# A change to a kernel

A Trainium2 kernel in raw Bass. Each change is traced through the code before it is run; then its result is given, and at the end why.

## The inputs

The reference program's inputs, by name, type and shape:

~~~text
L0_attn_x: float32 [8, 1024, 256]
L0_attn_w_qkva: float32 [768, 256]
L0_attn_gamma: float32 [256]
L0_ffn_router_w: float32 [256, 8]
L0_ffn_w0_kernel: float32 [8, 256, 1368]
L0_ffn_w1_kernel: float32 [8, 256, 1368]
L0_ffn_wo_kernel: float32 [8, 1368, 256]
~~~

## The kernel

This version passes the check below. Parts that the changes do not touch are left out, as marked.

~~~python
from contextlib import ExitStack
import numpy as np
import concourse.bass as bass
from concourse import mybir
F32 = mybir.dt.float32
F32R = mybir.dt.float32r
BF16 = mybir.dt.bfloat16
I32 = mybir.dt.int32
ALU = mybir.AluOpType
ACT = mybir.ActivationFunctionType
AXX = mybir.AxisListType.X
P = 128
# ... lines 13 to 32 left out
class Chain:
# ... lines 34 to 36 left out
        self.turn, self.n = turn, done
    def link(self, instruction):
        self.n += 1
        instruction.then_inc(self.sem, 1)
        wait(self.eng, self.sem, self.turn, self.per, self.n)
    def end(self):
        assert self.n == self.per, (self.n, self.per)
def lines(ap):
    return ap.rearrange("p (i q c) -> p q i c", q=4, c=4)
def build(nc, x_in, w_qkva, gamma_in, router_in, w0_in, w1_in, wo_in, out):
    G, S, D = x_in.shape
    E, _, H = w0_in.shape
    CAP = (2 * S // E + 3) // 4 * 4
    KD = D // P
    TILES = S // P
    HT = TILES // 2
    T = HT * P
    NCH = 3 * D // P
    HC = -(-H // P)
    SHORT = 8
# ... lines 57 to 62 stand in the diff
    PW = D // NB
    GT1, GT2, EX1, TOK, SRC = range(5)
    ESLOTS = G * CAP
    NSLOT = E * ESLOTS
    FT = ESLOTS // T
    FJ = T // P
    NTOK = G * S
    UCOL = 2 * KD * P
    WCOL = UCOL + D
    STAGES = 4
    XSLOTS = 3
    XG = TILES * D
    LEAD = 96
    AHEAD = 12
    assert (G, KD, TILES, FT, T, FJ) == (8, 2, 8, 4, 512, 4) and E * 16 <= P
    assert HF == P // 2 and 0 < HR and GATE_REST + HR <= P
    slots = nc.dram_tensor("slots", [NSLOT + 4 * S, REC], F32, kind="Internal").ap()
    x2_rows = [nc.dram_tensor(f"x2_rows{t}", [2 * S + 1, D], F32, kind="Internal").ap() for t in range(FT)]
    out_rows = out.rearrange("g s c -> (g s) c")
    with ExitStack() as ctx:
        def sb(name, shape, dt=F32):
            return ctx.enter_context(nc.sbuf_tensor(name, shape, dt))
        def sem(name):
            return ctx.enter_context(nc.semaphore(name))
        xring = sb("xring", [P, XSLOTS * XG])
        rows2 = sb("rows2", [P, 2, FJ, D])
        rows = sb("rows", [P, 2, TILES, D])
        sb("lead", [P, LEAD])
        xn = sb("xn", [P, HT, D])
        def ahead(name):
            sb(name + "_lead", [P, P - AHEAD - 4])
            tile = sb(name, [P, 2 * KD * T + 8], F32R)[:, 4:4 + 2 * KD * T]
            sb(name + "_tail", [P, AHEAD - 4])
            return tile.rearrange("p (b k t) -> p b k t", b=2, k=KD)
        xThi = ahead("xThi")
        xTlo = ahead("xTlo")
        wThi = sb("wThi", [P, KD, 3 * D], F32R)
        wTlo = sb("wTlo", [P, KD, 3 * D], F32R)
        sig = sb("sig", [P, KD, T])
        y = sb("y", [P, 2, KD, T])
        z = sb("z", [P, 2, KD, T])
        x2nT = sb("x2nT", [P, KD, T])
        whi = sb("whi", [P, HC, UCOL], F32R)
# ... lines 106 to 111 stand in the diff
        before = sb("before", [P, P], BF16)
        ones = sb("ones", [P, P], BF16)
        router = sb("router", [P, KD, E])
        gamma = sb("gamma", [P, KD])
        halves = sb("halves", [P, 2, HT])
        rank = sb("rank", [P, E])
        dump = sb("dump", [P, 2, 2 * TILES])
        tokid = sb("tokid", [P, TILES])
        expert_no = sb("expert_no", [P, 1])
        st1 = sb("st1", [P, 2, HT, 6])
        mv1 = sb("mv1", [P, 2, HT, 2])
        ve1 = sb("ve1", [P, 2, HT])
        sc1 = sb("sc1", [P, 2, 2, HT])
        nb1 = sb("nb1", [P, 2, 2, HT])
        st2 = sb("st2", [P, 2, HT, 6])
        mv2 = sb("mv2", [P, 2, HT, 2])
        ve2 = sb("ve2", [P, 2, HT])
        sc2 = sb("sc2", [P, 2, HT])
        nb2 = sb("nb2", [P, 2, HT])
        mx = sb("mx", [P, TILES])
# ... lines 132 to 145 left out
        part = sb("part", [P, FJ, D])
        gsel = sb("gsel", [P, 2, FJ])
        gslot = sb("gslot", [P, 2, FJ])
        records = sb("records", [P, RING, TILES, REC])
        slot_records = sb("slot_records", [P, FT, FJ, REC])
        fill = sb("fill", [P, 2, FJ, REC])
        zero = sb("zero", [P, D // P])
        wraw = rows[:, 0].rearrange("p j c -> p (j c)")[:, 0:NCH * D].rearrange("p (c d) -> p c d", c=NCH)
        ysb = xring[:, 0:2 * FJ * D].rearrange("p (b j c) -> p b j c", b=2, j=FJ)
        gel = sig
        hf = y[:, 0]
        value_low, value = y[0:HF, 1, 0, :], y[0:HF, 1, 1, :]
        def columns(hc):
            return P if hc != SHORT else HS
        def first_column(hc):
            return hc * P - (P - HS if hc > SHORT else 0)
# ... lines 162 to 164 left out
        pieces = rows[:, 0].rearrange("p j c -> p (j c)").rearrange("p (b j s c) -> p b j s c", b=2, j=FJ, s=NB)
# ... lines 166 to 176 left out
        def in_drain(e, t):
            return e == 0 and t < 2
        KEPT = range(5, HC)
        SPARE = {5: 0, 6: 1, 7: 2}
        assert (HC, KEPT[-1], UCOL) == (11, 10, T)
        def final(e, t):
            return e == E - 1 and t == FT - 1
        def h_high(e, t, hc):
            if final(e, t) and hc in SPARE:
                return whi[:, SPARE[hc], :]
            return hhi[:, hc % 3, :]
        def h_low(e, t, hc):
            if final(e, t) and hc in SPARE:
                return wlo[:, SPARE[hc], :]
            return hlo[:, hc % 3, :]
# ... lines 192 to 194 left out
        def wq_part(w, n):
            return w[:, :, WQ_ORDER[n] * D:(WQ_ORDER[n] + 1) * D]
        def up_gate(e, t, hc):
            return bank[2] if (HC * t + hc) % 2 == 0 or in_drain(e, t) else bank[6]
        def up_value(e, t, hc):
            return bank[0] if e > 0 and (HC * t + hc) % 2 else bank[3]
        def y_half(e, t, j):
            if in_drain(e, t):
                return yb[j // 2][:, (j % 2) * D:(j % 2 + 1) * D]
            return yb[j][:, 0:D]
        def bank_user(e, t, hc):
            c = HC * t + hc
            return c - 1 if in_drain(e, t) or (e, t, hc) == (0, 2, 0) else c - 2
# ... lines 208 to 256 left out
        w_staged = [sem(f"w_staged{i}") for i in range(STAGES)]
        w_hi0 = sem("w_hi0")
        w_split0 = sem("w_split0")
        w_hi = sem("w_hi")
        w_split = sem("w_split")
        rows_loaded = [sem(f"rows_loaded{i}") for i in range(2)]
        rest_made = sem("rest_made")
# ... lines 264 to 277 left out
        h_lo = sem("h_lo")
        down = sem("down")
# ... lines 280 to 285 left out
        def xslot(g, h, j, n=1):
            at = (g.value % XSLOTS) * XG + (h * HT + j) * D
            return xring[:, bass.ds(at, n * D)]
# ... lines 289 to 296 left out
        def live(i, ahead):
            return 0 <= i.value + ahead < G
        def experts(eng, fn):
            for e in range(E):
                fn(e, e == E - 1)
        def weight_loads(sync, e, hc):
            n, at = columns(hc), first_column(hc)
            c = slice(at, at + n)
            s = hc % STAGES
            if hc == SHORT:
                order = "o (k p) h -> p (o k) h" if e == 0 else "o (p k) h -> p (o k) h"
                blocks = short_blocks(stage[:, s, 0:UCOL])
                for w, b, to, a, m in ((w0_in, 0, 0, 0, HF), (w1_in, 0, HF, HF, HR),
                                       (w0_in, 0, GATE_REST, HF, HR), (w1_in, KD, 0, 0, HF)):
                    sync.dma_start(blocks[:, b:b + KD, to:to + m],
                                   w[bass.ds(e, 1), :, at + a:at + a + m].rearrange(order, p=P)).then_inc(
                                       w_staged[s], 16)
            else:
                for k, w in enumerate((w0_in, w1_in)):
                    order = "o (k p) h -> p (o k) h" if e == 0 else "o (p k) h -> p (o k) h"
# ... lines 317 to 329 stand in the diff
        @block.sync
        def _(sync):
            def ring_half(g, h):
                at = (g.value % XSLOTS) * XG + h * HT * D
                return xring[:, bass.ds(at, HT * D)].rearrange("p (j c) -> p j c", j=HT)
            def load_x(g, h):
                if g.value >= XSLOTS:
                    wait(sync, x1_stored[h], g, 16, -16 * (XSLOTS - 1))
                    wait(sync, norm2, g, 2, -2 * XSLOTS + h + 1)
                wait(sync, x_loaded[h], g, 16, 0)
                sync.dma_start(
                    ring_half(g, h),
                    x_in[bass.ds(g.value, 1), h * T:(h + 1) * T, :].rearrange("o (j p) c -> p (o j) c", p=P),
                ).then_inc(x_loaded[h], 16)
            def store_x1(g, h):
                wait(sync, x1_done, g, 2, h + 1)
                wait(sync, x1_stored[h], g, 16, 0)
                sync.dma_start(
                    out[bass.ds(g.value, 1), h * T:(h + 1) * T, :].rearrange("o (j p) c -> p (o j) c", p=P),
                    ring_half(g, h),
                ).then_inc(x1_stored[h], 16)
            def first_weights(a, b):
                for hc in range(a, b):
                    sync.wait_ge(w_split0, chunk_before(hc) + 1)
                    weight_loads(sync, 0, hc)
            def store_x2(g, h):
                wait(sync, norm2, g, 2, h + 1)
                wait(sync, x2_stored[h], g, 16, 0)
                at = g.parity * S + h * T
                sync.dma_start(x2_rows[g.value // 2][at:at + T, :].rearrange("(j p) c -> p j c", p=P),
                               rows[:, g.parity, h * HT:(h + 1) * HT, :]).then_inc(x2_stored[h], 16)
            def empty_slots():
                tile_slots = slots[0:NSLOT, :].rearrange("(e t p j) c -> t p e (j c)", e=E, t=FT, j=FJ)
                for t in range(FT):
                    src = fill[:, t // 2, :, :].rearrange("p j c -> p (j c)")
                    sync.dma_start(tile_slots[t], src.unsqueeze(1).to_broadcast([P, E, FJ * REC])).then_inc(emptied, 16)
                    sync.dma_start(x2_rows[t][2 * S:2 * S + 1, :].rearrange("o (p c) -> p (o c)", p=P),
                                   zero[:, :]).then_inc(emptied, 16)
            def move_pieces(n):
                p = n % 2
                sync.wait_ge(rows_loaded[p], 16 * FJ * (n // 2 + 1))
# ... lines 371 to 385 left out
            for hc in range(STAGES):
# ... lines 387 to 397 left out
            def load_records(e, t):
# ... lines 399 to 404 left out
                src = slots[0:NSLOT, :].rearrange("(e s) c -> e s c", e=E)[bass.ds(e, 1), t * T:(t + 1) * T, :]
# ... lines 406 to 423 left out
            sync.wait_ge(w_split0, HC)
            def expert(e, last):
                for t in range(FT):
# ... lines 427 to 430 left out
                    if t == FT - 1 and not last:
                        for hc in range(HC):
                            sync.wait_ge(w_split, HC * e + HC + chunk_before(hc) + 1)
                            weight_loads(sync, e + 1, hc)
                            if hc == STAGES:
# ... lines 436 to 439 left out
            sync.wait_ge(added, 16 * FJ * FT * E)
        @block.gpsimd
        def _(pool):
# ... lines 443 to 456 left out
            pool.iota(fill[:, :, :, SRC].bitcast(I32), pattern=[[0, 2], [0, FJ]], base=2 * S, channel_multiplier=0)
# ... lines 458 to 460 left out
            pool.iota(fill[:, 0, :, TOK].bitcast(I32), pattern=[[1, FJ]], base=NTOK - T, channel_multiplier=FJ)
            pool.iota(fill[:, 1, :, TOK].bitcast(I32), pattern=[[1, FJ]], base=0,
                      channel_multiplier=FJ).then_inc(fill_made, 1)
# ... lines 464 to 487 left out
            def scatter(a, b):
                for n in range(a, b):
# ... lines 490 to 496 left out
                    for k in range(2):
                        pool.indirect_dma_start(
                            slots[:, :], bass.IndirectOffsetOnAxis(sloti[:, g.ring(RING), k, t:t + 1], 0),
                            records[:, g.ring(RING), t, :], None).then_inc(scattered[t // HT][g.parity], 16)
            def gather(e, t):
# ... lines 502 to 510 left out
                for j in range(FJ):
                    idx = slot_records[:, t, j, SRC:SRC + 1].bitcast(I32)
                    pool.indirect_dma_start(rows2[:, p, j, :], None, x2_rows[t][:, :],
                                            bass.IndirectOffsetOnAxis(idx, 0)).then_inc(rows_loaded[p], 16)
# ... lines 515 to 544 left out
            pool.wait_ge(rows_loaded[1], 16 * FJ)
# ... lines 546 to 550 left out
            def adds(e, t):
                for j in range(FJ):
                    pool.wait_ge(y_read, FT * FJ * e + FJ * t + j + 1 + FJ)
                    idx = slot_records[:, t, j, TOK:TOK + 1].bitcast(I32)
                    pool.indirect_dma_start(out_rows, bass.IndirectOffsetOnAxis(idx, 0),
                                            ysb[:, t % 2, j, :], None, compute_op=ALU.add).then_inc(added, 16)
                if not final(e, t):
                    pool.wait_ge(added, 16 * FJ * FT * e + 16 * FJ * (t + 1))
# ... lines 559 to 575 left out
        def _(act):
            act.sem_inc(y_read, FJ)
# ... lines 578 to 594 left out
            def split1(g, h):
                if g.value == 0:
                    act.wait_ge(consts_loaded, 32)
                wait(act, t1, g, 2, h + 1)
                for k in range(KD):
                    act.activation(xThi[:, h, k, :], tA[k][:, :], ACT.Copy, scale=gamma[:, k:k + 1]).then_inc(split_hi, 1)
            def normalise2(g, h):
                wait(act, fac2, g, 2, h + 1)
                wait(act, x2_stored[h], g, 16, -16)
                wait(act, t2, g, 2, h - 3)
                for j in range(HT):
                    last = act.activation(rows[:, g.parity, h * HT + j, :], xslot(g, h, j), ACT.Identity,
                                          bias=nb2[:, h, j:j + 1], scale=sc2[:, h, j:j + 1])
                last.then_inc(norm2, 1)
            def read_t2(g, h):
                wait(act, t2, g, 2, h + 1)
                wait(act, logits, g, 2, h)
                for k in range(KD):
                    act.activation(x2nT[:, k, :], tC[k][:, :], ACT.Copy).then_inc(x2nT_done, 1)
            def exponent(g):
                wait(act, shifted, g, 1, 1)
                act.activation(ex[:, :, :], dl[:, :, :], ACT.Exp).then_inc(exps, 1)
# ... lines 617 to 626 stand in the diff
                    act.activation(xThi[:, t % 2, k, :], tr[:, :], ACT.Copy).then_inc(fx_hi, 1)
                else:
                    act.wait_ge(turned, KD * FT * (e - 1) + KD * t + k + 1)
                    act.activation(xThi[:, t % 2, k, :], rowsT[:, k, :], ACT.Copy).then_inc(fx_hi, 1)
            def step(i):
                A, B, C, Dg = live(i, 1), live(i, 0), live(i, -1), live(i, -2)
                first = first_chunks.get(i.value, ())
                if i.value == -1:
                    normalise1(Turn(0), 0)
                    projection_weights(1)
                    split1(Turn(0), 0)
                    projection_weights(2)
                    normalise1(Turn(0), 1)
                    sigmoid(Turn(0), 0, 0)
                    first_weights(0)
                    return
                if B:
                    split1(i, 1)
                if B and i.value > 0:
                    sigmoid(i, 0, 0)
# ... lines 647 to 671 left out
                    normalise1(i.plus(1), 1)
                for hc in first:
                    first_weights(hc)
            pipeline(step)
            act.wait_ge(scan_done, 4 * G)
            def drain(t, hc):
                if (t, hc) == (0, 1):
                    exponent(before_last)
                if (t, hc) == (0, 7):
                    normalise2(last_group, 0)
                if (t, hc) == (0, 8):
                    read_t2(last_group, 0)
                if (t, hc) == (0, 9):
                    normalise2(last_group, 1)
                if (t, hc) == (0, 10):
                    read_t2(last_group, 1)
                if (t, hc) == (1, 1):
                    exponent(last_group)
            def next_weights(e, hc):
# ... lines 691 to 697 stand in the diff
                    for hc in range(HC):
                        n = columns(hc)
                        c = HC * t + hc
                        act.wait_ge(up0, HC * FT * e + c + 1)
                        if hc == SHORT:
                            act.activation(gel[0:HF, hc % 2, :], up_gate(e, t, hc)[0:HF, :], ACT.Gelu_apprx_tanh)
                            act.activation(gel[HF:n, hc % 2, :], up_gate(e, t, hc)[GATE_REST:GATE_REST + HR, :],
                                           ACT.Gelu_apprx_tanh).then_inc(gelu_done, 1)
                            act.wait_ge(up1, HC * FT * e + c + 1)
                            act.activation(value_low, up_value(e, t, hc)[HF:2 * HF, :], ACT.Copy).then_inc(low_copied, 1)
                        else:
                            act.activation(gel[0:n, hc % 2, :], up_gate(e, t, hc)[0:n, :],
                                           ACT.Gelu_apprx_tanh).then_inc(gelu_done, 1)
                        act.wait_ge(mul_done, HC * FT * e + c + 1 + FREE_MUL)
                        user = c - 3 if hc >= 3 else c - hc - HC + max(q for q in range(HC) if q % 3 == hc)
                        if final(e, t) and hc in KEPT:
# ... lines 714 to 719 stand in the diff
                        if e == 0:
                            drain(t, hc)
                        if fetch and hc >= 3:
                            next_weights(e, hc - 3)
                        if e > 0 and t == 0 and hc < 3:
                            next_weights(e - 1, HC - 3 + hc)
                    act.wait_ge(gate_done, FT * e + t + 1)
                    act.wait_ge(y_read, FJ * (FT * e + t + 1))
                    if final(e, t):
                        act.wait_ge(rows_free, FT * e + t + 1)
                    if (e, t) == (0, 0):
                        for h in range(2):
                            act.wait_ge(x1_stored[h], 16 * G)
                    for j in range(FJ):
                        if final(e, t):
                            act.wait_ge(final_rows, j + 1)
                        elif j == FJ - 1:
                            act.wait_ge(down, HC * FT * e + HC * (t + 1) + FREE_DOWN)
                        else:
                            filled = j // 2 * 2 + 2 if in_drain(e, t) else j + 1
                            act.wait_ge(rows_done, (FJ - 1) * (FT * e + t) + min(filled, FJ - 1))
                        if in_drain(e, t) or final(e, t):
                            if j == FJ // 2 and not final(e, t):
                                act.wait_ge(down, HC * FT * e + HC * (t + 1) + FREE_DOWN)
                            act.activation(ysb[:, t % 2, j, :], y_half(e, t, j), ACT.Copy,
                                           scale=gslot[:, t % 2, j:j + 1]).then_inc(y_read, 1)
                        else:
                            act.activation(part[:, j, :], yb[j][:, D:2 * D], ACT.Copy,
# ... lines 748 to 750 left out
        def _(dve):
            dve.sem_inc(w_split, HC)
# ... lines 753 to 756 left out
            MIN_VAR = LN_EPS * NORM_MIN ** 2 / D
# ... lines 758 to 771 left out
            def factors1(g):
                wait(dve, pow1, g, 1, 3)
                dve.scalar_tensor_tensor(out=nb1[:, g.parity], in0=mv1[:, :, :, 0], scalar=-1.0, in1=sc1[:, g.parity],
                                         op0=ALU.mult, op1=ALU.mult).then_inc(fac1, 1)
# ... lines 776 to 778 left out
            def factors_half(g, h):
                dve.wait_ge(pow1, 2 * g.value + h + 1)
                dve.scalar_tensor_tensor(out=nb1[:, g.parity, h, :], in0=mv1[:, h, :, 0], scalar=-1.0,
                                         in1=sc1[:, g.parity, h, :], op0=ALU.mult, op1=ALU.mult).then_inc(fac1, 1)
            def split1(g, h, k):
                wait(dve, split_hi, g, 4, 2 * h + k + 1)
                dve.scalar_tensor_tensor(out=xTlo[:, h, k, :], in0=tA[k][:, :], scalar=gamma[:, k:k + 1],
                                         in1=xThi[:, h, k, :].bitcast(F32), op0=ALU.mult,
                                         op1=ALU.subtract).then_inc(split_lo, 1)
            def scan(g, h, ch):
# ... lines 789 to 791 left out
                dve.tensor_tensor_scan(y[:, h, ch, :], sig[:, ch, :], pkv[:, :],
                                       0.0 if h == 0 else y[:, 0, ch, T - 1:T], ALU.mult, ALU.add).then_inc(scan_done, 1)
            def outputs(g, h, ch):
# ... lines 795 to 798 left out
                dve.tensor_tensor(z[:, h, ch, :], pq[:, :], y[:, h, ch, :], ALU.mult).then_inc(z_done, 1)
            def residual(g, h, m):
                wait(dve, back, g, 2, h + 1)
                at = xslot(g, h, 2 * m, 2)
                ins = dve.tensor_tensor(at, at, tC[m][:, :], ALU.add)
# ... lines 804 to 819 left out
            def factors2(g, h):
                wait(dve, pow2, g, 2, h + 1)
                dve.scalar_tensor_tensor(out=nb2[:, h, :], in0=mv2[:, h, :, 0], scalar=-1.0, in1=sc2[:, h, :],
                                         op0=ALU.mult, op1=ALU.mult).then_inc(fac2, 1)
# ... lines 824 to 833 left out
            def choice(g, n):
# ... lines 835 to 843 left out
                elif n == 1:
                    dve.tensor_tensor(dl[:, :, :], lg3, over_experts(mx[:, :]), ALU.subtract).then_inc(shifted, 1)
# ... lines 846 to 849 left out
                elif n == 4:
                    dve.tensor_tensor(raw[:, :, :], ex[:, :, :], over_experts(rs[:, :]), ALU.mult).then_inc(choose_chain, 1)
# ... lines 852 to 856 left out
                elif n in (7, 13):
                    dve.tensor_tensor(dl[:, :, :], eq[:, :, :], ranks, ALU.mult).then_inc(choose_chain, 1)
# ... lines 859 to 863 left out
                elif n == 10:
                    dve.scalar_tensor_tensor(out=flat(ex[:, :, :]), in0=flat(first_mask), scalar=0.0,
                                             in1=flat(raw[:, :, :]), op0=ALU.is_equal,
                                             op1=ALU.mult).then_inc(choose_chain, 1)
# ... lines 868 to 873 left out
            def placing(g, n):
# ... lines 875 to 879 left out
                elif n == 1:
                    dve.tensor_tensor(pos[:, 0, :, :], cum[:, 0, 0:TILES, :], first_mask, ALU.mult)
# ... lines 882 to 886 left out
                elif n == 3:
                    wait(dve, cum_read, g, 1, 1)
                    dve.tensor_tensor(pos[:, 1, :, :], pos[:, 1, :, :], second_mask, ALU.mult).then_inc(place_chain, 1)
# ... lines 890 to 893 left out
                elif n == 5:
# ... lines 895 to 897 left out
                    dve.scalar_tensor_tensor(out=row_gates, in0=psel[:, :, :], scalar=float(CAP), in1=gate[:, :, :],
                                             op0=ALU.is_lt, op1=ALU.mult).then_inc(place_chain, 1)
                elif n == 6:
                    dve.scalar_tensor_tensor(out=slotf[:, :, :], in0=top[:, :, :], scalar=-float(ESLOTS),
                                             in1=psel[:, :, :], op0=ALU.mult, op1=ALU.add).then_inc(place_chain, 1)
                elif n == 7:
                    wait(dve, place_chain, g, 7, 5)
                    dve.scalar_tensor_tensor(out=slotf[:, :, :].rearrange("p k t -> p (k t)"),
                                             in0=slotf[:, :, :].rearrange("p k t -> p (k t)"),
                                             scalar=float(E * ESLOTS + g.value * CAP), in1=dump[:, g.parity],
                                             op0=ALU.add, op1=ALU.subtract).then_inc(place_chain, 1)
                elif n == 8:
                    wait(dve, place_chain, g, 7, 6)
                    dve.scalar_tensor_tensor(out=slotf[:, :, :], in0=row_gates, scalar=0.0, in1=slotf[:, :, :],
                                             op0=ALU.not_equal, op1=ALU.mult).then_inc(place_chain, 1)
# ... lines 913 to 916 left out
                elif n == 10:
                    dve.tensor_scalar(row[:, :, EX1], top[:, 0, :], -1.0, float(E), ALU.mult, ALU.add)
# ... lines 919 to 921 left out
            def projection_weights(n):
# ... lines 923 to 928 left out
                dve.tensor_tensor(wq_part(wTlo, n), wq_raw(n), wq_part(wThi, n).bitcast(F32),
                                  ALU.subtract).then_inc(wq_lo, 1)
            def gates(e, t):
                dve.wait_ge(records_loaded[t], 16 * (e + 1))
                record = slot_records[:, t]
                dve.scalar_tensor_tensor(out=gsel[:, 0, :], in0=record[:, :, EX1], scalar=expert_no[:, :],
                                         in1=record[:, :, GT1], op0=ALU.is_equal, op1=ALU.mult)
                in_gate.begin(Turn(e), t)
                in_gate.link(dve.scalar_tensor_tensor(out=gsel[:, 1, :], in0=record[:, :, EX1],
                                                      scalar=expert_no[:, :], in1=record[:, :, GT2],
                                                      op0=ALU.not_equal, op1=ALU.mult))
                dve.tensor_tensor(gslot[:, t % 2, :], gsel[:, 0, :], gsel[:, 1, :], ALU.add).then_inc(gate_done, 1)
            def prepare(e, t, k):
                p = t % 2
                dve.wait_ge(fx_hi, KD * FT * e + KD * t + k + 1)
                dve.tensor_tensor(xTlo[:, p, k, :], tr[:, :] if e == 0 else rowsT[:, k, :],
                                  xThi[:, p, k, :].bitcast(F32), ALU.subtract).then_inc(fx_lo, 1)
            def turn_rows(e, t, k):
                n, p = FT * e + t, t % 2
# ... lines 948 to 953 stand in the diff
                                  ALU.subtract)
                if hc == SHORT:
                    high = short_blocks(whi[:, hc, :])[:, KD:2 * KD]
                    raw_value = short_blocks(stage[:, hc % STAGES, 0:UCOL])[:, KD:2 * KD]
                    dve.tensor_tensor(high[:, :, HF:2 * HF], raw_value[:, :, 0:HF], high[:, :, 0:HF].bitcast(F32),
                                      ALU.subtract)
# ... lines 960 to 967 stand in the diff
                variance_half(Turn(0), 0)
                factors_half(Turn(0), 0)
                projection_weights(0)
                statistics1(Turn(0), 1)
                spread1(Turn(0), 1)
                variance_half(Turn(0), 1)
                dve.wait_ge(consts_loaded, 32)
                for k in range(KD):
                    split1(Turn(0), 0, k)
                factors_half(Turn(0), 1)
                projection_weights(1)
                projection_weights(2)
                statistics1(Turn(1), 0)
                spread1(Turn(1), 0)
                variance_half(Turn(1), 0)
            def step(i):
                S, A, B, C, Dg = (live(i, n) for n in (2, 1, 0, -1, -2))
                first, ahead, back1, back2 = i.plus(2), i.plus(1), i.plus(-1), i.plus(-2)
                if C:
# ... lines 987 to 1124 left out
                    place(before_last, 0, 4)
                if (t, hc) == (0, 10):
                    place(before_last, 4, 12)
                if (t, hc) == (1, 0):
                    choose(last_group, 0, 2)
                if (t, hc) == (1, 2):
                    choose(last_group, 2, 9)
                if (t, hc) == (1, 3):
                    choose(last_group, 9, 16)
                if (t, hc) == (1, 5):
                    place(last_group, 0, 4)
                if (t, hc) == (1, 6):
                    place(last_group, 4, 12)
            def rows_out(e, t):
                dve.wait_ge(rows_free, FT * e + t + 1)
                for j in range(FJ):
                    dve.wait_ge(part_done, FJ * (FT * e + t - 2) + j + 1)
                    dve.scalar_tensor_tensor(out=ysb[:, t % 2, j, :], in0=y_half(e, t, j),
                                             scalar=gslot[:, t % 2, j:j + 1], in1=part[:, j, :],
                                             op0=ALU.mult, op1=ALU.add).then_inc(y_read, 1)
# ... lines 1145 to 1152 stand in the diff
                    for hc in range(HC):
                        n = columns(hc)
# ... lines 1155 to 1162 stand in the diff
                            dve.tensor_tensor(value, up_value(e, t, hc)[0:HF, :], value_low,
                                              ALU.add).then_inc(value_made, 1)
                            dve.wait_ge(value_made, FT * e + t + 1)
                            dve.tensor_tensor(hf[0:HF, hc % 2, :], value, gel[0:HF, hc % 2, :],
                                              ALU.mult).then_inc(mul_done, 1)
                        else:
# ... lines 1169 to 1176 stand in the diff
                            turn_rows(*divmod(FT * e + t + 1, FT), TURN.index(hc))
                        if hc == PREPARE[0] and t < FT - 1:
                            gates(e, t + 1)
                        elif hc == PREPARE[0] and not last:
                            in_gate.begin(Turn(e), FT)
                            in_gate.link(dve.tensor_scalar(expert_no[:, :], expert_no[:, :], 1.0, None, ALU.add))
                            gates(e + 1, 0)
                        if hc in PREPARE and (t < FT - 1 or not last):
                            prepare(*(e, t + 1) if t < FT - 1 else (e + 1, 0), PREPARE.index(hc))
                        if fetch and hc >= 3:
                            next_weights(e, hc - 3)
                        if e > 0 and t == 0 and hc < 3:
                            next_weights(e - 1, HC - 3 + hc)
                    if not (in_drain(e, t) or final(e, t)):
                        rows_out(e, t)
            experts(dve, expert)
        @block.tensor
        def _(pe):
            pe.sem_inc(down, FREE_DOWN)
            pe.wait_ge(consts_made, 1)
            PARTS = ((0, 0), (0, 1), (1, 0))
            PROJECTED = ((0, 0), (1, 0), (0, 1))
            def third(g, h, ch, part):
                n = 2 * h + ch
                if (g.value, n) == (0, 0):
                    pe.wait_ge(wq_lo, ("kv", "a", "q").index(part) + 1)
                if (g.value, n, part) == (0, 0, "kv"):
# ... lines 1204 to 1209 left out
                if part == "a":
                    wait(pe, sig_done, g, 4, n)
                    project(pa, 2, h, ch).then_inc(a_done, 1)
                elif part == "kv":
# ... lines 1214 to 1218 left out
            def project(dst, which, h, ch, parts=(0, 3)):
                cols = slice((which * KD + ch) * P, (which * KD + ch + 1) * P)
                for m in range(*parts):
                    wp, xp = PROJECTED[m]
                    for k in range(KD):
                        last = pe.matmul(lines(dst[:, :]), (wThi, wTlo)[wp][:, k, cols],
                                         lines((xThi, xTlo)[xp][:, h, k, :]),
# ... lines 1226 to 1239 left out
            def transpose_back(g, h):
# ... lines 1241 to 1245 left out
                for j in range(HT):
                    for k in range(KD):
                        at = (j % 2) * D + k * P
                        last = pe.transpose(tC[j // 2][:, at:at + P], z[:, h, k, j * P:(j + 1) * P], ident[:, :])
# ... lines 1250 to 1260 left out
            def route(g, h):
# ... lines 1262 to 1265 left out
                for j in range(HT):
                    for k in range(KD):
                        at = (h * HT + j) * E
                        last = pe.matmul(lg[:, at:at + E], x2nT[:, k, j * P:(j + 1) * P], router[:, k, :],
                                         start=k == 0, stop=k == KD - 1)
                last.then_inc(logits, 1)
            def count(g):
                wait(pe, masks, g, 1, 1)
                pe.matmul(cum, before[:, :], mask[:, :, :, :], start=True, stop=False)
                for t in range(TILES):
                    rest = TILES - t
                    last = pe.matmul(cum[:, :, t + 1:TILES + 1, :], ones[:, :],
                                     mask[:, :, t:t + 1, :].to_broadcast([P, 2, rest, E]),
# ... lines 1279 to 1287 left out
            def prepare(e, t, k):
# ... lines 1289 to 1291 left out
                if k == 0:
                    pe.wait_ge(rows_loaded[p], 16 * FJ * (t // 2 + 1))
                else:
                    pe.wait_ge(fx_lo, KD * FT * e + KD * t + k)
                for j in range(FJ):
# ... lines 1297 to 1363 left out
            pe.wait_ge(w_split0, HC)
            def up_chunk(e, t, hc):
                c = HC * t + hc
                if t == 0:
                    pe.wait_ge(w_split, HC * e + hc + 1)
# ... lines 1369 to 1371 left out
                if user in range(SHORT, HC * FT, HC):
                    pe.wait_ge(rest_made, FT * e + user // HC + 1)
# ... lines 1374 to 1379 left out
                n = P if hc != SHORT else GATE_REST + HR
                for m, (wp, xp) in enumerate(PARTS):
                    for k in range(KD):
                        at = k * P
                        last = pe.matmul(lines(up_gate(e, t, hc)[0:n, :]), (whi, wlo)[wp][:, hc, at:at + n],
                                         lines((xThi, xTlo)[xp][:, t % 2, k, :]),
                                         start=m == 0 and k == 0, stop=m == 2 and k == KD - 1)
                last.then_inc(up0, 1)
                if (e, t, hc) == (0, 0, 0):
                    pe.wait_ge(scan_done, 4 * G)
                else:
                    pe.wait_ge(mul_done, HC * FT * e + c + FREE_MUL - (1 if e > 1 or (e, c > 1) == (1, True) else 0))
                if hc == SHORT:
                    for xp, n in ((0, 2 * HF), (1, HF)):
                        for k in range(KD):
                            at = (KD + k) * P
                            last = pe.matmul(lines(up_value(e, t, hc)[0:n, :]), whi[:, hc, at:at + n],
                                             lines((xThi, xTlo)[xp][:, t % 2, k, :]),
                                             start=xp == 0 and k == 0, stop=xp == 1 and k == KD - 1,
                                             skip_group_check=True)
                    last.then_inc(up1, 1)
                    return
                for m, (wp, xp) in enumerate(PARTS):
                    for k in range(KD):
                        at = (KD + k) * P
                        last = pe.matmul(lines(up_value(e, t, hc)[:, :]), (whi, wlo)[wp][:, hc, at:at + P],
# ... lines 1406 to 1412 stand in the diff
                if in_drain(e, t) or final(e, t):
                    pe.matmul(lines(y_half(e, t, j)), high, lines(wo[0:n, hc, 0, :]),
                              start=hc == 0 and (final(e, t) or j % 2 == 0), stop=False, skip_group_check=True)
                    pe.matmul(lines(y_half(e, t, j)), high, lines(wo[0:n, hc, 1, :]),
                              start=False, stop=False, skip_group_check=True)
                else:
                    pe.matmul(lines(yb[j][:, :]), high, lines(wo[0:n, hc, :, :].rearrange("p s c -> p (s c)")),
                              start=hc == 0, stop=end, skip_group_check=True)
                return pe.matmul(lines(y_half(e, t, j)), low, lines(wo[0:n, hc, 0, :]),
                                 start=False, stop=end, skip_group_check=True)
            def down_chunk(e, t, hc):
                pe.wait_ge(h_lo, HC * FT * e + HC * t + hc + 1)
                if hc == 0:
                    pe.wait_ge(y_read, FT * FJ * e + FJ * t + FJ)
                if (e, t, hc) == (0, 0, 0):
# ... lines 1428 to 1433 stand in the diff
                        last.then_inc(rows_done, 1)
                last.then_inc(down, 1)
            def down_rows():
                e, t = E - 1, FT - 1
                done = HC * FT * e + HC * t
                pe.wait_ge(h_lo, done + HC - 1)
                for j, chunks in ((0, KEPT[:-1]), (1, KEPT[:2])):
                    for hc in chunks:
                        down_block(e, t, hc, j)
                pe.wait_ge(h_lo, done + HC)
                for j, chunks in enumerate((KEPT[-1:], KEPT[2:], KEPT, KEPT)):
                    for hc in chunks:
                        last = down_block(e, t, hc, j)
                    last.then_inc(final_rows, 1)
            def expert(e, last):
                for t in range(FT):
                    for hc in range(HC):
                        up_chunk(e, t, hc)
                        if hc in PREPARE and (t < FT - 1 or not last):
                            prepare(*(e, t + 1) if t < FT - 1 else (e + 1, 0), PREPARE.index(hc))
                        if e == 0:
                            drain(t, hc)
                        if hc >= 2 and not (final(e, t) and hc - 2 in KEPT):
                            down_chunk(e, t, hc - 2)
                    if final(e, t):
# ... lines 1459 to 1481 left out
~~~

## The check

Each version is built for the chip and then run in the instruction-level simulator with its race detector on. The run must end, and the outputs must be finite and agree with the reference within bounds. A version can fail by a data race, a semaphore race, a deadlock, NaN or inf, wrong values, a read of memory that it has not written, or a refusal by the build. The simulator fills memory that was never written with NaN and refuses most reads of bytes that still belong to an earlier tile.

## Change 1, to the kernel above

~~~diff
--- before.py
+++ after.py
@@ -57,6 +57,8 @@
     HS = H - (HC - 1) * P
     HF, HR = HS // 32 * 32, HS % 32
     GATE_REST = HF + 32
+    LOW, REST = HF, HF + 32
+    assert REST == (T // P - 1) * 32
     REC = 8
     RING = 4
     NB = P // 32
@@ -106,6 +108,8 @@
         wlo = sb("wlo", [P, HC, UCOL], F32R)
         wo = sb("wo", [P, HC, 2, D], F32R)
         stage = sb("stage", [P, STAGES, WCOL])
+        wo_rest = sb("wo_rest", [P, D], F32R)
+        h_rest = sb("h_rest", [P, P], F32R)
         hhi = sb("hhi", [P, 3, T], F32R)
         hlo = sb("hlo", [P, 3, T], F32R)
         ident = sb("ident", [P, P])
@@ -317,13 +321,15 @@
                     src = w[bass.ds(e, 1), :, c].rearrange(order, p=P)
                     dst = stage[:, s, k * KD * P:(k + 1) * KD * P].rearrange("p (k h) -> p k h", k=KD)[:, :, 0:n]
                     sync.dma_start(dst, src).then_inc(w_staged[s], 16)
-            sync.dma_start(stage[0:n, s, 2 * KD * P:WCOL],
-                           wo_in[bass.ds(e, 1), c, :].rearrange("o h m -> h (o m)")).then_inc(w_staged[s], 16)
+            for to, a, m in ((0, 0, HF), (LOW, 0, 32), (REST, HF, HR)) if hc == SHORT else ((0, 0, n),):
+                sync.dma_start(stage[to:to + m, s, UCOL:WCOL],
+                               wo_in[bass.ds(e, 1), at + a:at + a + m, :].rearrange("o h m -> h (o m)")).then_inc(
+                                   w_staged[s], 16)
         first_chunks = {-1: (0,), 0: (1, 2), 1: (3, 4), 2: (5, 6), 3: (7,), 4: (8,), 5: (9,), 6: (10,)}
         assert HC == 11
         def staged(eng, e, hc):
             s = hc % STAGES
-            loads = [5 if c == SHORT else 3 for c in range(s, HC, STAGES)]
+            loads = [7 if c == SHORT else 3 for c in range(s, HC, STAGES)]
             eng.wait_ge(w_staged[s], 16 * (sum(loads) * e + sum(loads[:hc // STAGES + 1])))
         def chunk_before(hc):
             return hc - STAGES if hc >= STAGES else max(c for c in range(HC) if c % STAGES == hc) - HC
@@ -617,10 +623,18 @@
             def projection_weights(n):
                 act.wait_ge(wq_t, n + 1)
                 act.activation(wq_part(wThi, n), wq_raw(n), ACT.Copy).then_inc(wq_hi, 1)
+            def high_out_weights(hc):
+                raw_out = stage[:, hc % STAGES, UCOL:WCOL]
+                if hc != SHORT:
+                    return act.activation(wo[:, hc, 0, :], raw_out, ACT.Copy)
+                n = REST + HR
+                act.activation(wo[0:n, hc, 0, :], raw_out[0:n, :], ACT.Copy)
+                act.activation(wo[LOW:REST, hc, 1, :], raw_out[32:HF, :], ACT.Copy)
+                return act.activation(wo[REST:n, hc, 1, :], raw_out[REST:n, :], ACT.Copy)
             def first_weights(hc):
                 staged(act, 0, hc)
                 act.activation(whi[:, hc, :], stage[:, hc % STAGES, 0:UCOL], ACT.Copy)
-                act.activation(wo[:, hc, 0, :], stage[:, hc % STAGES, UCOL:WCOL], ACT.Copy).then_inc(w_hi0, 1)
+                high_out_weights(hc).then_inc(w_hi0, 1)
             def prepare(e, t, k):
                 if e == 0:
                     act.wait_ge(ft, KD * t + k + 1)
@@ -691,7 +705,7 @@
                 staged(act, e + 1, hc)
                 act.wait_ge(down, HC * FT * e + HC * (FT - 1) + hc + 1 + FREE_DOWN)
                 act.activation(whi[:, hc, :], stage[:, hc % STAGES, 0:UCOL], ACT.Copy)
-                act.activation(wo[:, hc, 0, :], stage[:, hc % STAGES, UCOL:WCOL], ACT.Copy).then_inc(w_hi, 1)
+                high_out_weights(hc).then_inc(w_hi, 1)
             def expert(e, last):
                 for t in range(FT):
                     fetch = t == FT - 1 and not last
@@ -714,6 +728,12 @@
                             user = c - 6
                         if not (final(e, t) and hc in SPARE):
                             act.wait_ge(down, HC * FT * e + user + 1 + FREE_DOWN)
+                        if hc == SHORT:
+                            for j in range(FJ):
+                                act.activation(h_rest[32 * j:32 * j + HR, :],
+                                               hf[REST:REST + HR, hc % 2, j * P:(j + 1) * P], ACT.Copy)
+                            act.activation(h_low(e, t, hc)[0:HF, :], hf[0:HF, hc % 2, :], ACT.Copy)
+                            n = REST + HR
                         act.activation(h_high(e, t, hc)[0:n, :], hf[0:n, hc % 2, :], ACT.Copy).then_inc(h_hi, 1)
                         if hc in PREPARE and (t < FT - 1 or not last):
                             prepare(*(e, t + 1) if t < FT - 1 else (e + 1, 0), PREPARE.index(hc))
@@ -948,6 +968,14 @@
                 dve.wait_ge(pieces_moved[p], moved(n))
                 blocks = pieces[:, p].rearrange("p j s c -> p (j s c)").rearrange("p (n i k) -> p k n i", i=32, k=KD)
                 dve.transpose(rowsT[:, k, :].rearrange("p (n i) -> p n i", i=32), blocks[:, k]).then_inc(turned, 1)
+            def low_out_weights(hc):
+                raw_out, high = stage[:, hc % STAGES, UCOL:WCOL], wo[:, hc, 0, :].bitcast(F32)
+                if hc != SHORT:
+                    return dve.tensor_tensor(wo[:, hc, 1, :], raw_out, high, ALU.subtract)
+                rest = slice(REST, REST + HR)
+                for j in range(FJ):
+                    dve.tensor_tensor(wo_rest[32 * j:32 * j + HR, :], raw_out[rest, :], high[rest, :], ALU.subtract)
+                return dve.tensor_tensor(wo[0:HF, hc, 1, :], raw_out[0:HF, :], high[0:HF, :], ALU.subtract)
             def low_weights(hc):
                 n = UCOL if hc != SHORT else KD * P
                 dve.tensor_tensor(wlo[:, hc, 0:n], stage[:, hc % STAGES, 0:n], whi[:, hc, 0:n].bitcast(F32),
@@ -960,8 +988,7 @@
             def first_weights(hc):
                 dve.wait_ge(w_hi0, hc + 1)
                 low_weights(hc)
-                dve.tensor_tensor(wo[:, hc, 1, :], stage[:, hc % STAGES, UCOL:WCOL], wo[:, hc, 0, :].bitcast(F32),
-                                   ALU.subtract).then_inc(w_split0, 1)
+                low_out_weights(hc).then_inc(w_split0, 1)
             def first_steps():
                 statistics1(Turn(0), 0)
                 spread1(Turn(0), 0)
@@ -1145,8 +1172,7 @@
             def next_weights(e, hc):
                 dve.wait_ge(w_hi, HC * e + hc + 1)
                 low_weights(hc)
-                dve.tensor_tensor(wo[:, hc, 1, :], stage[:, hc % STAGES, UCOL:WCOL], wo[:, hc, 0, :].bitcast(F32),
-                                  ALU.subtract).then_inc(w_split, 1)
+                low_out_weights(hc).then_inc(w_split, 1)
             def expert(e, last):
                 for t in range(FT):
                     fetch = t == FT - 1 and not last
@@ -1155,8 +1181,8 @@
                         c = HC * t + hc
                         dve.wait_ge(gelu_done, HC * FT * e + c + 1)
                         if hc == SHORT:
-                            dve.tensor_tensor(hf[HF:n, hc % 2, :], up_gate(e, t, hc)[HF:n, :], gel[HF:n, hc % 2, :],
-                                              ALU.mult).then_inc(rest_made, 1)
+                            dve.tensor_tensor(hf[REST:REST + HR, hc % 2, :], up_gate(e, t, hc)[HF:n, :],
+                                              gel[HF:n, hc % 2, :], ALU.mult).then_inc(rest_made, 1)
                         dve.wait_ge(up1, HC * FT * e + c + 1)
                         if hc == SHORT:
                             dve.wait_ge(low_copied, FT * e + t + 1)
@@ -1169,8 +1195,16 @@
                             dve.tensor_tensor(hf[0:n, hc % 2, :], up_value(e, t, hc)[0:n, :], gel[0:n, hc % 2, :],
                                               ALU.mult).then_inc(mul_done, 1)
                         dve.wait_ge(h_hi, HC * FT * e + c + 1)
-                        dve.tensor_tensor(h_low(e, t, hc)[0:n, :], hf[0:n, hc % 2, :], h_high(e, t, hc)[0:n, :].bitcast(F32),
-                                          ALU.subtract).then_inc(h_lo, 1)
+                        high, low = h_high(e, t, hc), h_low(e, t, hc)
+                        if hc == SHORT:
+                            for to, a, m in ((low[LOW:REST], 32, 32), (low[REST:REST + HR], REST, HR),
+                                             (high[LOW:REST], 0, 32)):
+                                last = dve.tensor_tensor(to, hf[a:a + m, hc % 2, :], high[a:a + m].bitcast(F32),
+                                                         ALU.subtract)
+                            last.then_inc(h_lo, 1)
+                        else:
+                            dve.tensor_tensor(low[0:n, :], hf[0:n, hc % 2, :], high[0:n, :].bitcast(F32),
+                                              ALU.subtract).then_inc(h_lo, 1)
                         if e == 0:
                             drain(t, hc)
                         if hc in TURN and FT <= FT * e + t + 1 < E * FT:
@@ -1406,7 +1440,23 @@
                                          lines((xThi, xTlo)[xp][:, t % 2, k, :]),
                                          start=m == 0 and k == 0, stop=m == 2 and k == KD - 1)
                 last.then_inc(up1, 1)
+            def down_rest(e, t, j):
+                if in_drain(e, t) or final(e, t):
+                    rest, high = slice(REST, REST + HR), h_high(e, t, SHORT)[REST:REST + HR, j * P:(j + 1) * P]
+                else:
+                    rest, high = slice(32 * j, 32 * j + HR), h_rest[32 * j:32 * j + HR, :]
+                return pe.matmul(lines(y_half(e, t, j)), high, lines(wo_rest[rest, :]), start=False, stop=False,
+                                 skip_group_check=True)
+            def down_short(e, t, j):
+                n = REST + HR
+                for h, part in ((h_high, 0), (h_low, 1)):
+                    last = pe.matmul(lines(y_half(e, t, j)), h(e, t, SHORT)[0:n, j * P:(j + 1) * P],
+                                     lines(wo[0:n, SHORT, part, :]), start=False, stop=False, skip_group_check=True)
+                return last
             def down_block(e, t, hc, j):
+                if hc == SHORT:
+                    down_short(e, t, j)
+                    return down_rest(e, t, j)
                 n = columns(hc)
                 high, low = (h(e, t, hc)[0:n, j * P:(j + 1) * P] for h in (h_high, h_low))
                 end = hc == HC - 1
@@ -1428,6 +1478,13 @@
                     pe.wait_ge(z_done, 4 * G)
                 if (e, t, hc) == (0, 2, 0):
                     pe.wait_ge(cum_read, G)
+                if hc == SHORT and not (in_drain(e, t) or final(e, t)):
+                    for j in range(FJ):
+                        down_short(e, t, j)
+                    for j in range(FJ):
+                        last = down_rest(e, t, j)
+                    last.then_inc(down, 1)
+                    return
                 for j in range(FJ):
                     last = down_block(e, t, hc, j)
                     if hc == HC - 1 and j < FJ - 1:
~~~

### Trace

1. Hunks in order.
- `LOW, REST = HF, HF + 32`, with an assertion on REST.
- New SBUF tiles `wo_rest` [128,256] and `h_rest` [128,128], both F32R.
- The output-weight load of chunk 8 becomes three DMAs on `w_staged[0]`, and its load count goes from 5 to 7.
- ACT: `high_out_weights` writes `wo[:, 8, 0]` and part of `wo[:, 8, 1]`, in both weight paths.
- ACT, chunk 8: four copies into `h_rest`, one into `h_low[0:HF]`, and `h_high[0:n]` with n = REST+HR.
- DVE: `low_out_weights` writes `wo_rest` and `wo[0:HF, 8, 1]`, in both weight paths.
- DVE, chunk 8: the rest product lands at `hf[REST:]`; three subtractions replace one.
- PE: `down_rest` and `down_short`, with a separate loop in `down_chunk`; banks `yb`.

2. Constants. `HF == P // 2` gives HF = 64, so LOW = 64 and REST = 96. T//P - 1 = 3 and 3·32 = 96, so the assertion holds. G·CAP/512 = 4 fixes CAP = 256 and hence E = 8. HR is below 32, so REST+HR is at most 127. SHORT is 8, in stage slot 0.

3. Space. The growth is 1024 + 512 = 1536 bytes per partition. Visible tiles before the change:
- xring 24576, rows2 8192, rows 16384, lead 384, xn 4096: 53632.
- xThi and xTlo with borders 17408, wThi and wTlo 12288, sig 4096, y and z 16384, x2nT 4096: 107904 so far.
- whi, wlo, wo 67584; stage 12288; hhi, hlo 12288; ident, before, ones 1024: 201088.
- router to mx 1100, part 4096, gsel and gslot 64, records 1024, slot_records 512, fill 256, zero 8: 208148.

Against about 208 KiB, about 4,700 bytes remain, or about 3,100 after the growth. They must hold the tiles of left-out lines 132 to 145. The names used in the printed choice and placing code (ex, dl, raw, eq at 256 each, pos 512, sloti 256, and small ones) come to roughly 2.3 KB. It probably fits, but the total cannot be formed exactly; this stays a small risk.

4. Loads. For hc = 8, `at` = 1024. DMA one puts rows 1024..1087 at partitions 0..63, DMA two 1024..1055 at 64..95, DMA three 1088 upward at 96..96+HR. Does the wait count match? Four weight DMAs plus three make 7; `loads` for s = 0 is [3,3,7]. The wait for e = 0, hc = 8 is 16·13 = 208; for e = 1, hc = 0 it is 256. Each reload first waits for the split of the previous user of its slot, so only one chunk is in flight per semaphore and each threshold means everything landed. The conditional iterable ends in `((0, 0, n),)`, a one-element tuple, which is right.

5. Is any stage row read unwritten? ACT reads `raw_out[0:n]` with n = 96+HR, exactly the rows the three DMAs cover. `raw_out[32:HF]` lies inside. Closed.

6. Algebra, writing h, l for high and low of hf and W, w for those of the weights.
- `wo[:, 8, 0]`: W(0..63), W(0..31), W(rest).
- `wo[:, 8, 1]`: w(0..63) from DVE, W(32..63) from ACT, W(rest) from ACT.
- `h_high`: h(0..63), then DVE's `(high[LOW:REST], 0, 32)` gives l(0..31), then h(rest).
- `h_low`: h(0..63) by ACT, l(32..63), l(rest).

Product 0 gives hW(0..63) + lW(0..31) + hW(rest). Product 1 gives hw(0..63) + lW(32..63) + lW(rest). `down_rest` adds h(rest)·w(rest). All three terms occur once per row. In ordinary passes other chunks put hw in columns D:2D and the two halves are summed at the end with the same `gslot`; putting chunk 8's whole sum in 0:D leaves the total unchanged.

7. The rest product. `up_gate[HF:n]` holds the value rest (w1 block at HF), and gel[HF:n] is gelu of the gate rest. The output goes to hf rows 96 upward. One input is PSUM, one SBUF, both starting at 64; legal. Does ACT see it? ACT waits for `mul_done`, which DVE increments after a later product; DVE waits on `value_made` in between, and its queue is FIFO by the Trainium skill's PSUM page.

8. ACT copies `hf[0:n]` including rows 64..95, which chunk 8 no longer writes. Are these written? hc % 2 = 0, so chunk 6 of the same pass wrote all 128 rows of `hf[:, 0]`: finite, and ordered by an earlier `mul_done`. The stale copy lands in `high[64:96]`; DVE overwrites it after `dve.wait_ge(h_hi, ...)`. PE reads after `h_lo`, incremented on the third subtraction. Closed.

9. WAR on the high and low tiles. ACT now writes `h_low[0:64]` itself. Slot 8%3 = 2 was last read by chunk 5, user = c-3, and ACT waits on `down` for it before these copies. In the final pass 5 sits in `SPARE`, so the slot's last reader is chunk 2, c-6, matching `user = c - 6`. DVE's writes to low rows 64.. follow `h_hi`, hence that wait. hf is next written at chunk 10 by DVE, after its `h_hi` wait.

10. `h_rest` reuse. Its last reader is chunk 8 one pass earlier, c-11. Waiting for `down` of c-3 or c-6 covers it. All four blocks are written before `h_hi`, so PE's `h_lo` wait covers the read. In drain and final passes PE uses `h_high[96:]` instead, with `wo_rest[96:]`.

11. `wo_rest` reuse. DVE writes it in `low_out_weights(8)` after `w_hi`; ACT raised `w_hi` only after `down` counted chunk 8 of pass FT-1. `down` on that chunk is attached to the last `down_rest`. PE's read in the next expert follows its `w_split` wait at t == 0, hc = 8, and the increment is on the last DVE instruction, after the four blocks. In expert 0, `pe.wait_ge(w_split0, HC)` covers it. The same chain covers ACT's new write to `wo[LOW:, 8, 1]`.

12. Operand partitions. DVE pairs of SBUF inputs start together: raw and high at 96 or 0; hf and high at 32, 96 or 0. No pair crosses quadrants, the hang the VectorE page describes. Outputs start at 0, 32, 64, 96, and no access from 32, 64 or 96 leaves its 32-row quadrant, except rest-free ranges starting at 0. Low operands are F32R tiles written as F32R.

13. PE row tiles. `h_rest[32*j : 32*j+HR]` and `wo_rest` at the same start land in row group j; the TensorE page allows starts 0/32/64/96. Can two row tiles meet in one PSUM bank, which the PSUM page says raises a collision? In the ordinary pass, `down_rest` j writes `yb[j]`, four different banks. The `down_short` matmuls before use all row groups, as does the next chunk. In drain, `down_rest` uses rows 96.. in a bank shared with j's neighbour, but the matmuls either side span all four groups, so none runs in a disjoint group. Closed, though the Trainium skill does not say how F32R behaves in a 32-row tile.

14. Accumulation flags. Chunk 8 is never hc 0, so start=False is right. It is never HC-1 either, so stop=False is right, including `down_rows`, where chunk 10 comes last for each j. `final_rows` and `down` attach to the returned last matmul.

15. Weighing. Values, counts and orders agree. The riskiest new access is ACT's early write to `h_low[0:HF]`, closed by `act.wait_ge(down, HC * FT * e + user + 1 + FREE_DOWN)`; next are the tight SBUF total and F32R row tiles, neither shown to fail. The forecast is a pass.

Verdict before the run: it passes the check (chance of passing: 82 in 100).

### Result

The version deadlocked.

~~~text
DeadlockException: Deadlock detected!
simulate(): machine quiescent with 41 timeline(s) still parked — deadlock:
  core 0 I-12471: parked on SemWait { wait: SyncWait { sync_type: semaphore, id: 182, ant_name: Some("mul_done"), wait_mode: sem_ge_imm, wait_value: Some(44), wait_reg: None }, receive_overhead_ns: 29 }
  core 0 I-1249
~~~

## Trying a fix

The message, cut after its first entry, shows an unmet wait for `mul_done` to reach 44; FREE_MUL is unprinted, so its chunk is uncertain. On DVE, change 1 assigns `last = dve.tensor_tensor(...)` inside `expert(e, last)`, overwriting the flag. Python does this at build time, from chunk 8 of pass 0. At t = 3 of expert 0, `fetch = t == FT - 1 and not last` becomes false, so DVE omits `next_weights` for hc 0 to 7, and later `not last` tests are spoiled too. Sync then waits for `w_split` 12 before loading chunk 4 of expert 1; it stays 11. ACT, whose flag is intact, cannot pass `staged(act, 1, 4)`. Gelu and `mul_done` stop. The repair must leave the parameter untouched: rename the local variable. ACT's and PE's printed `expert` bodies never assign `last`.

~~~diff
--- before.py
+++ after.py
@@ -1200,7 +1200,7 @@
                             for to, a, m in ((low[LOW:REST], 32, 32), (low[REST:REST + HR], REST, HR),
                                              (high[LOW:REST], 0, 32)):
-                                last = dve.tensor_tensor(to, hf[a:a + m, hc % 2, :], high[a:a + m].bitcast(F32),
-                                                         ALU.subtract)
-                            last.then_inc(h_lo, 1)
+                                ins = dve.tensor_tensor(to, hf[a:a + m, hc % 2, :], high[a:a + m].bitcast(F32),
+                                                        ALU.subtract)
+                            ins.then_inc(h_lo, 1)
                         else:
                             dve.tensor_tensor(low[0:n, :], hf[0:n, hc % 2, :], high[0:n, :].bitcast(F32),
~~~

With `last` again the Boolean argument, DVE emits the splits, gates and preparations that ACT, PE and sync expect, and `w_split` can reach 12. The third subtraction still raises `h_lo` once. No count or space changes. The deadlock hid everything from expert 1 onward: reuse of `wo_rest` across experts, and the final pass with `down_rows`. Their printed waits order those accesses, so only a modest risk remains. Chance of passing: 88 in 100.

The patched version passed the check.

The run confirms that renaming the local variable removes the deadlock and that the forecast accesses from expert 1 onward pass the check; it does not settle which instruction held the reported wait, and the patched version was not run on a chip. `PREPARE` and part of PE's `prepare` are left out, so it is also open whether the skipped DVE `prepare` calls stalled PE before the missing splits stopped ACT; both come from the same rebound flag. The patch cures the fault: DVE's skipped calls return with their own waits and increments, and the patch writes no new wait and changes no threshold. It gives up no part of the change and no overlap, and the printed code shows no other place to mend.

## Why change 1 failed

The rule is Python scoping, read from the code: an assignment in a function body rebinds its parameter for the rest of that call. Before the change nothing printed in DVE's `expert` assigned `last`, so every engine unrolled the same schedule from the same flag. The increments are absent from the program, so a chip would hang too; not run.

The trace in hindsight. No step visited the name `last`. Step 1 reduced the hunk to "three subtractions replace one", and steps 6, 9 and 12 checked operands and order only. The assumption was that a local name for the last instruction is free, as it is in PE's `down_chunk`. The same hunk's surroundings show otherwise: `def expert(e, last):` above it, and `elif hc == PREPARE[0] and not last:` below it in the same loop body. Tracing t = 3 of expert 0 on DVE after chunk 8 of t = 0 would have exposed the missing calls.

Step 11 relied on PE's `w_split` wait for later experts without checking that DVE still issues the splits that its count includes. Step 15's "counts and orders agree" is therefore false for the failing version.

Step 2 also overreached: FT = 4 alone does not fix CAP = 256, since ESLOTS // T floors. The deadlock did not depend on it.

To carry over. When an edit assigns a new local inside a kernel-building function, check that name against the function's parameters and its later reads in the unrolled loop; a rebound flag can drop one engine's increments while the others still wait for them.
